# A change to a kernel

A Trainium2 kernel in Tile for eight cores. Each change is traced through the code before it is run; then its result is given, and at the end why.

## The inputs

From the reference program:

~~~python
kernel_name = 'mk_flamingo_gated_d1_seqx_r8_244991'
~~~

The reference program's inputs, by name, type and shape, before any split over the cores:

~~~text
x: bfloat16 [2, 512, 128]
ctx_768: bfloat16 [2, 154, 96]
g_xattn: bfloat16 [1]
g_ffn: bfloat16 [1]
L0_xattn_Wq: bfloat16 [128, 128]
L0_xattn_bq: bfloat16 [128]
L0_xattn_Wk: bfloat16 [96, 128]
L0_xattn_bk: bfloat16 [128]
L0_xattn_Wv: bfloat16 [96, 128]
L0_xattn_bv: bfloat16 [128]
L0_xattn_Wo: bfloat16 [128, 128]
L0_xattn_bo: bfloat16 [128]
L0_ffn_gate_w: bfloat16 [128, 8]
L0_ffn_w1: bfloat16 [8, 128, 512]
L0_ffn_b1: bfloat16 [8, 512]
L0_ffn_w2: bfloat16 [8, 512, 128]
L0_ffn_b2: bfloat16 [8, 128]
~~~

## The kernel

This version passes the check below.

~~~python
from concourse import mybir
BF = mybir.dt.bfloat16
F16 = mybir.dt.float16
F32 = mybir.dt.float32
AF = mybir.ActivationFunctionType
OP = mybir.AluOpType
AX = mybir.AxisListType
ET = mybir.EngineType
def input_shard_spec():
    return {
        "x": ("core_a", ("core_b", "hbm"), None),
        "ctx_768": ("core_a", None, None),
    }
def kernel(tc, ins, outs):
    nc = tc.nc
    out = outs[0]
    pe, dve, act, pool, sp = nc.tensor, nc.vector, nc.scalar, nc.gpsimd, nc.sync
    with tc.sbuf_pool(name="sb", bufs=1) as sb, tc.psum_pool(name="ps", bufs=1) as ps:
        def S(shape, dt, name):
            return sb.tile(shape, dt, name=name)
        def P(shape, dt, name, bank):
            return ps.tile(shape, dt, name=name, offset=bank * 2048)
        ident = S([128, 128], BF, "ident")
        onesb = S([128, 128], BF, "onesb")
        negb = S([128, 128], BF, "negb")
        cmat = S([128, 128], BF, "cmat")
        x_s = S([128, 128], BF, "x_s")
        c_s = S([77, 192], BF, "c_s")
        wk = S([97, 128], BF, "wk")
        wv = S([97, 128], BF, "wv")
        wq = S([128, 128], BF, "wq")
        wo = S([128, 128], BF, "wo")
        bq = S([128, 1], BF, "bq")
        bqf = S([128, 1], F32, "bqf")
        bo = S([128, 1], BF, "bo")
        gw = S([128, 8], BF, "gw")
        g2 = S([128, 2], BF, "g2")
        w1 = S([128, 8, 512], BF, "w1")
        w2 = S([128, 8, 4, 128], BF, "w2")
        b1z = S([128, 512], BF, "b1z")
        b2z = S([128, 128], BF, "b2z")
        eps = S([128, 1], F32, "eps")
        cT = S([97, 256], BF, "cT")
        Vm = S([128, 4, 160], F16, "Vm")
        Vr = S([128, 544], F16, "Vr")
        OM = S([128, 160], F16, "OM")
        OR = S([128, 544], F16, "OR")
        ohP = S([128, 4, 32], F16, "ohP")
        mask = S([128, 4], F32, "mask")
        w1_d = ins["L0_ffn_w1"].rearrange("e d h -> d e h")
        w2_d = ins["L0_ffn_w2"].rearrange("e (p c) d -> p e (c d)", c=4)
        with tc.manual_schedule(engines={ET.PE, ET.Activation, ET.DVE, ET.Pool, ET.SP}):
            act.preload_act_table_set("natural_log_exp_and_others")
            dve.memset(onesb[:], 1.0)
            sp.dma_start(out=x_s[:], in_=ins["x"][0, :, :])
            sp.dma_start(out=wq[:], in_=ins["L0_xattn_Wq"][:, :])
            sp.dma_start(out=c_s[:], in_=ins["ctx_768"][0, :, :].rearrange("(p t) d -> p (t d)", t=2))
            sp.dma_start(out=wk[0:96, :], in_=ins["L0_xattn_Wk"][:, :])
            sp.dma_start(out=wv[0:96, :], in_=ins["L0_xattn_Wv"][:, :])
            sp.dma_start(out=g2[:, 0:1], in_=ins["g_xattn"][:].unsqueeze(0).to_broadcast([128, 1]))
            sp.dma_start(out=g2[:, 1:2], in_=ins["g_ffn"][:].unsqueeze(0).to_broadcast([128, 1]))
            sp.dma_start(out=wo[:], in_=ins["L0_xattn_Wo"][:, :])
            pool.affine_select(ident[:], onesb[:], pattern=[[-1, 128]], compare_op=OP.is_equal, fill=0.0, base=0, channel_multiplier=1)
            pool.dma_start(out=wk[96:97, :], in_=ins["L0_xattn_bk"][:].unsqueeze(0))
            pool.dma_start(out=bq[:], in_=ins["L0_xattn_bq"][:].unsqueeze(1))
            pool.dma_start(out=wv[96:97, :], in_=ins["L0_xattn_bv"][:].unsqueeze(0))
            pool.dma_start(out=gw[:], in_=ins["L0_ffn_gate_w"][:, :])
            pool.dma_start(out=bo[:], in_=ins["L0_xattn_bo"][:].unsqueeze(1))
            dve.memset(b1z[:], 0.0)
            dve.memset(b2z[:], 0.0)
            for g in range(4):
                (sp, pool)[g % 2].dma_start(out=b1z[32 * g : 32 * g + 8, :], in_=ins["L0_ffn_b1"][:, :])
            pool.dma_start(out=b2z[0:8, :], in_=ins["L0_ffn_b2"][:, :])
            for i in range(4):
                e = slice(2 * i, 2 * i + 2)
                sp.dma_start(out=w1[:, e, :], in_=w1_d[:, e, :])
                sp.dma_start(out=w2[:, e, :, :].rearrange("p e c d -> p e (c d)"), in_=w2_d[:, e, :])
            dve.memset(negb[:], -1.0)
            dve.memset(eps[:], 1e-5)
            dve.memset(cT[:], 0.0)
            dve.memset(cT[96:97, 0:128], 1.0)
            dve.memset(cT[96:97, 128:256].rearrange("p (g k) -> p g k", g=4)[:, :, 0:26], 1.0)
            dve.memset(Vm[:], 0.0)
            dve.memset(OM[:], 0.0)
            dve.memset(OM[:].rearrange("p (j f) -> p j f", f=40)[:, :, 0:8], 1.0)
            dve.tensor_reduce(mask[:], ident[:].rearrange("p (q j d) -> p j q d", q=4, j=4), AX.XY, OP.add)
            p_xT = P([128, 128], BF, "p_xT", 0)
            pe.transpose(p_xT[:], x_s[:], ident[:])
            st1 = S([128, 6], F32, "st1")
            ag1 = S([128, 2], F32, "ag1")
            dve.bn_stats(st1[:], x_s[:])
            dve.bn_aggr(ag1[:], st1[:])
            xT = S([128, 128], BF, "xT")
            act.activation(xT[:], p_xT[:], AF.Copy)
            p_cs = P([128, 128], F32, "p_cs", 5)
            pe.matmul(p_cs[:], lhsT=negb[:], rhs=wq[:])
            ln1 = S([128, 1], F32, "ln1")
            rs1 = S([128, 1], F32, "rs1")
            act.activation(ln1[:], ag1[:, 1:2], AF.Ln, bias=eps[:])
            ncs = S([128, 128], F32, "ncs")
            act.activation(ncs[:], p_cs[:], AF.Copy)
            act.activation(rs1[:], ln1[:], AF.Exp, scale=-0.5)
            p_XW = P([128, 128], F32, "p_XW", 3)
            pe.matmul(p_XW[:], lhsT=xT[:], rhs=wq[:])
            p_cT = P([96, 160], BF, "p_cT", 1)
            pe.transpose(p_cT[:, 0:77], c_s[:, 0:96], ident[0:77, 0:77])
            pe.transpose(p_cT[:, 80:157], c_s[:, 96:192], ident[0:77, 0:77])
            XW = S([128, 128], F16, "XW")
            dve.scalar_tensor_tensor(XW[:], ncs[:], ag1[:, 0:1], p_XW[:], OP.mult, OP.add)
            cTv = p_cT[:].rearrange("p (t k) -> p t k", t=2)
            act.activation(cT[0:96, 0:128].rearrange("p (t k) -> p t k", t=2), cTv[:, :, 0:64], AF.Copy)
            dve.tensor_copy(
                cT[0:96, 128:256].rearrange("p (g k) -> p g k", g=4)[:, :, 0:26].rearrange("p g (t k) -> p g t k", t=2),
                cTv[:, :, 64:77].unsqueeze(1).to_broadcast([96, 4, 2, 13]),
            )
            dg1 = S([128, 128], F16, "dg1")
            dve.tensor_scalar(dg1[:], ident[:], rs1[:], None, OP.mult)
            p_K = P([128, 160], F32, "p_K", 2)
            pe.matmul(p_K[:], lhsT=wk[:], rhs=cT[:, 0:160])
            p_Q = P([128, 128], F32, "p_Q", 5)
            pe.matmul(p_Q[:], lhsT=XW[:], rhs=dg1[:])
            p_V = P([128, 256], F32, "p_V", 4)
            pe.matmul(p_V[:, 0:128], lhsT=cT[:, 0:128], rhs=wv[:])
            pe.matmul(p_V[:, 128:256], lhsT=cT[:, 128:256], rhs=wv[:])
            act.activation(bqf[:], bq[:], AF.Copy)
            QT = S([128, 128], F16, "QT")
            act.activation(QT[:], p_Q[:], AF.Identity, bias=bqf[:])
            Km = S([128, 4, 160], F16, "Km")
            for j in range(2):
                dve.tensor_scalar(Km[:, j, :], p_K[:], mask[:, j : j + 1], None, OP.mult)
            dve.tensor_copy(
                Vm[:].rearrange("p q (j f) -> p q j f", f=40)[:, :, :, 0:8],
                p_V[:, 0:128].rearrange("p (q j d) -> p q j d", q=4, j=4),
            )
            for j in range(2, 4):
                dve.tensor_scalar(Km[:, j, :], p_K[:], mask[:, j : j + 1], None, OP.mult)
            dve.memset(Vr[:], 0.0)
            dve.memset(OR[:], 0.0)
            for g in range(4):
                s = slice(32 * g, 32 * g + 32)
                o = Vr[s, :].rearrange("p (c f) -> p c f", f=136)[:, :, 32 * g : 32 * g + 8]
                i = p_V[s, 128 + 32 * g : 160 + 32 * g].rearrange("p (c d) -> p c d", c=4)
                dve.tensor_copy(o, i)
                dve.memset(OR[32 * g : 32 * g + 26, :].rearrange("p (c f) -> p c f", f=136)[:, :, 32 * g : 32 * g + 8], 1.0)
            p_S = P([128, 4, 512], F32, "p_S", 0)
            p_R = P([128, 4, 128], F32, "p_R", 4)
            def scores(j):
                for q in range(4):
                    s = slice(32 * q, 32 * q + 32)
                    pe.matmul(p_S[:, q, 128 * j : 128 * j + 128], lhsT=Km[s, j, 0:128], rhs=QT[s, :])
            scores(0)
            scores(1)
            M = S([128, 264], F16, "M")
            dve.tensor_scalar(cmat[:], ident[:], -1.0 / 128, None, OP.add)
            pool.tensor_copy(M[:, 136:264], ident[:])
            dve.tensor_copy(M[:, 0:128], cmat[:])
            p_oT = P([128, 128], BF, "p_oT", 6)
            pe.transpose(p_oT[:], wo[:], ident[:])
            woT = S([128, 128], BF, "woT")
            dve.tensor_copy(woT[:], p_oT[:])
            p_g = P([128, 8], F32, "p_g", 7)
            pe.matmul(p_g[:], lhsT=cmat[:], rhs=gw[:])
            dve.tensor_copy(M[:, 128:136], p_g[:])
            scores(2)
            for c in range(4):
                for g in range(4):
                    s = slice(32 * g, 32 * g + 32)
                    pe.matmul(p_R[s, c, :], lhsT=Km[s, c, 128:160], rhs=QT[s, :], tile_position=(32 * g, 32 * g))
            scores(3)
            Pm = S([128, 4, 4, 128], BF, "Pm")
            Pr = S([128, 4, 128], BF, "Pr")
            p_O = P([128, 128], F32, "p_O", 5)
            p_Z = P([128, 128], F32, "p_Z", 7)
            sc = float(8 ** -0.5)
            ga = S([128, 2], F32, "ga")
            gsn = S([128, 2], F32, "gsn")
            gt = S([128, 2], F32, "gt")
            ge = S([128, 2], F32, "ge")
            gd = S([128, 2], F32, "gd")
            gr = S([128, 2], F32, "gr")
            gn = S([128, 2], F32, "gn")
            p_wm = P([128, 264], F32, "p_wm", 6)
            WoM = S([128, 264], F16, "WoM")
            p_bo = P([1, 264], F32, "p_bo", 6)
            boM = S([1, 264], F16, "boM")
            for j in (0, 1, 2, 4, 3):
                if j < 4:
                    act.activation(Pm[:, j, :, :], p_S[:, :, 128 * j : 128 * j + 128], AF.Exp, scale=sc)
                    kw = dict(start=j == 0, stop=j == 3, skip_group_check=True)
                    for q in range(4):
                        s = slice(32 * q, 32 * q + 32)
                        pe.matmul(p_Z[s, :], lhsT=OM[:, 32 * j : 32 * j + 32], rhs=Pm[:, j, q, :], **kw)
                    for q in range(4):
                        s = slice(32 * q, 32 * q + 32)
                        pe.matmul(p_O[s, :], lhsT=Vm[:, q, 32 * j : 32 * j + 32], rhs=Pm[:, j, q, :], **kw)
                else:
                    act.activation(Pr[:], p_R[:], AF.Exp, scale=sc)
                    kw = dict(start=False, stop=False, skip_group_check=True)
                    for c in range(4):
                        pe.matmul(p_Z[:], lhsT=OR[:, 128 * c : 128 * c + 128], rhs=Pr[:, c, :], **kw)
                        pe.matmul(p_O[:], lhsT=Vr[:, 128 * c : 128 * c + 128], rhs=Pr[:, c, :], **kw)
                if j == 0:
                    dve.scalar_tensor_tensor(ga[:], g2[:], -1.0, g2[:], OP.mult, OP.max)
                    dve.tensor_scalar(gsn[:], g2[:], 0.0, 2.0, OP.is_ge, OP.mult)
                    pe.matmul(p_wm[:], lhsT=woT[:], rhs=M[:])
                if j == 1:
                    act.activation(ge[:], ga[:], AF.Exp, scale=-2.0)
                    dve.tensor_scalar(gd[:], ge[:], 1.0, None, OP.add)
                    dve.tensor_scalar(gn[:], ge[:], -1.0, 1.0, OP.mult, OP.add)
                    dve.scalar_tensor_tensor(gn[:], gsn[:], -1.0, gn[:], OP.add, OP.mult)
                    dve.reciprocal(gr[:], gd[:])
                    dve.tensor_tensor(gt[:], gn[:], gr[:], OP.mult)
                    dve.tensor_scalar(WoM[:], p_wm[:], gt[:, 0:1], None, OP.mult)
                    pe.matmul(p_bo[:], lhsT=bo[:], rhs=M[:])
                    dve.tensor_scalar(boM[:], p_bo[:], gt[0:1, 0:1], None, OP.mult)
            lnZ = S([128, 128], F32, "lnZ")
            rZ = S([128, 128], F32, "rZ")
            oT = S([128, 128], F16, "oT")
            act.activation(lnZ[:], p_Z[:], AF.Ln)
            act.activation(rZ[:], lnZ[:], AF.Exp, scale=-1.0)
            dve.memset(ohP[:], 0.0)
            dve.tensor_tensor(oT[:], p_O[:], rZ[:], OP.mult)
            p_X = P([128, 264], F32, "p_X", 6)
            pe.matmul(p_X[:], lhsT=xT[:], rhs=M[:], start=True, stop=False)
            pe.matmul(p_X[:], lhsT=onesb[0:1, :], rhs=boM[:], start=False, stop=False)
            pe.matmul(p_X[:], lhsT=oT[:], rhs=WoM[:], start=False, stop=True)
            sq = S([128, 128], F32, "sq")
            ssq = S([128, 1], F32, "ssq")
            ln2 = S([128, 1], F32, "ln2")
            rs2 = S([128, 1], F32, "rs2")
            act.activation(sq[:], p_X[:, 0:128], AF.Square, accum_out=ssq[:])
            act.activation(ln2[:], ssq[:], AF.Ln, scale=1.0 / 128, bias=eps[:])
            act.activation(rs2[:], ln2[:], AF.Exp, scale=-0.5)
            act.preload_act_table_set("gelu_and_others")
            mx = S([128, 1], F32, "mx")
            oh = S([128, 8], F32, "oh")
            mA = S([128, 2], F32, "mA")
            x1 = S([128, 128], F16, "x1")
            dve.tensor_reduce(mx[:], p_X[:, 128:136], AX.X, OP.max)
            dve.tensor_copy(x1[:], p_X[:, 0:128])
            dve.tensor_scalar(oh[:], p_X[:, 128:136], mx[:], None, OP.is_equal)
            dve.tensor_reduce(mA[:], oh[:].rearrange("p (i t) -> p t i", t=2), AX.X, OP.max)
            dve.tensor_copy(ohP[:, :, 0:8], oh[:].unsqueeze(1).to_broadcast([128, 4, 8]))
            dg2 = S([128, 2, 128], F16, "dg2")
            p_oh = P([128, 128], F32, "p_oh", 5)
            pe.matmul(p_oh[:], lhsT=ohP[:].rearrange("p g e -> p (g e)"), rhs=ident[:])
            for t in range(2):
                dve.tensor_scalar(dg2[:, t, :], ident[:], rs2[:], mA[:, t : t + 1], OP.mult, OP.mult)
            p_n = P([128, 2, 128], F32, "p_n", 7)
            pe.matmul(p_n[:], lhsT=x1[:], rhs=dg2[:])
            ohT = S([128, 128], F16, "ohT")
            dve.tensor_copy(ohT[:], p_oh[:])
            xnT = S([128, 2, 128], F16, "xnT")
            dve.tensor_copy(xnT[:], p_n[:])
            b1v = b1z[:].rearrange("p (m c) -> p m c", c=4)
            p_h = [P([128, 4, 128], F32, f"p_h{i}", i) for i in range(4)]
            for c in range(4):
                for i in range(4):
                    s = slice(32 * i, 32 * i + 32)
                    pe.matmul(p_h[i][:, c, :], lhsT=b1v[s, :, c], rhs=ohT[s, :], start=c == 0, stop=False, skip_group_check=True)
            hr = S([128, 1], F32, "hr")
            hx = S([128, 1], F32, "hx")
            dve.tensor_scalar(hr[:], rs2[:], 0.5, None, OP.mult)
            dve.scalar_tensor_tensor(hx[:], mx[:], -1.0, hr[:], OP.mult, OP.mult)
            th = S([128, 8], F32, "th")
            act.activation(th[:], p_X[:, 128:136], AF.Tanh, scale=hr[:], bias=hx[:])
            td = S([128, 8], F32, "td")
            tr = S([128, 8], F32, "tr")
            te = S([128, 8], F32, "te")
            ts = S([128, 1], F32, "ts")
            tw = S([128, 1], F32, "tw")
            Gs = S([128, 8], F32, "Gs")
            sg = S([128, 1], F32, "sg")
            x1r = S([128, 128], F32, "x1r")
            dve.tensor_copy(x1r[:], p_X[:, 136:264])
            dve.tensor_scalar(td[:], th[:], -1.0, 1.0, OP.mult, OP.add)
            dve.reciprocal(tr[:], td[:])
            dve.scalar_tensor_tensor(te[:], th[:], 1.0, tr[:], OP.add, OP.mult)
            dve.tensor_reduce(ts[:], te[:], AX.X, OP.add)
            dve.reciprocal(tw[:], ts[:])
            dve.tensor_tensor(sg[:], tw[:], gt[:, 1:2], OP.mult)
            dve.tensor_scalar(Gs[:], oh[:], sg[:], None, OP.mult)
            h = []
            for i in range(4):
                for t in range(2):
                    w1v = w1[:, 2 * i + t, :].rearrange("p (m c) -> p m c", c=4)
                    for c in range(4):
                        pe.matmul(p_h[i][:, c, :], lhsT=w1v[:, :, c], rhs=xnT[:, t, :], start=False, stop=t == 1 and c == 3, skip_group_check=True)
                hi = S([128, 4, 128], BF, f"h{i}")
                act.activation(hi[:], p_h[i][:], AF.Gelu)
                h.append(hi)
            p_B = P([128, 128], F32, "p_B", 7)
            pe.matmul(p_B[:], lhsT=ohT[:], rhs=b2z[:])
            acc = S([128, 128], F32, "acc0")
            dve.scalar_tensor_tensor(acc[:], p_B[:], sg[:], x1r[:], OP.mult, OP.add)
            ybank = (4, 5, 6, 7)
            for i in range(4):
                for t in range(2):
                    e = 2 * i + t
                    p_Y = P([128, 128], F32, f"p_Y{e}", ybank[e % 4])
                    for c in range(4):
                        pe.matmul(p_Y[:], lhsT=h[i][:, c, :], rhs=w2[:, e, c, :], start=c == 0, stop=c == 3)
                    nacc = S([128, 128], BF, "mine") if e == 7 else S([128, 128], F32, f"acc{e + 1}")
                    dve.scalar_tensor_tensor(nacc[:], p_Y[:], Gs[:, e : e + 1], acc[:], OP.mult, OP.add)
                    acc = nacc
        every = S([128, 1024], BF, "every")
        with tc.collective(replica_groups=[list(range(8))], shared_outs=[every[:]], sems=1) as cc:
            (recv,) = cc.sems
            cc.remote_dma_broadcast_einops(every[:], acc[:], remote_sem=recv, repeat="R (p f) d -> S (R p) (f d)", sizes={"f": 8})
            cc.wait_inc(recv, 16, acquire=[every[:]])
        nc.sync.dma_start(out=out[:, :, :].flatten().rearrange("(p f) -> p f", p=128), in_=every[:])
~~~

## The check

Each version is built for the chip and then run in the instruction-level simulator with its race detector on. The run must end, and the outputs must be finite and agree with the reference within bounds. A version can fail by a data race, a semaphore race, a deadlock, NaN or inf, wrong values, a read of memory that it has not written, or a refusal by the build. The simulator fills memory that was never written with NaN and refuses most reads of bytes that still belong to an earlier tile. Tile gives a tile its slot at its first write; tiles of one tag take their slots in the order in which the code first writes them, while other ready work may be reordered; a deadlock over slots is found when the kernel is built. The race detector takes semaphore waits and drains, with what follows from them, as order. Queue order serves between TensorE's matmuls and transposes, except in the row-tile case below; on another engine it does not order a compute instruction's write after an earlier compute instruction's read, whatever the distance. It also counts as data races, when nothing orders them, two engines on one PSUM bank and 32-partition quadrant, reads included; two matmuls from different row tiles of one tiling mode into one bank and quadrant; and two Pool instructions in which different Q7 cores both read or both write the same 16 partitions, the cores being counted from each operand's start partition. A wait on an engine's compute instruction covers its earlier compute instructions. Most reads of SBUF or PSUM bytes last written under another tensor's name are refused, padding included.

## Change 1, to the kernel above

~~~diff
--- before.py
+++ after.py
@@ -49,6 +49,9 @@
         mask = S([128, 4], F32, "mask")
         w1_d = ins["L0_ffn_w1"].rearrange("e d h -> d e h")
         w2_d = ins["L0_ffn_w2"].rearrange("e (p c) d -> p e (c d)", c=4)
+        Km = [S([128, 160], F16, f"Km{j}") for j in range(4)]
+        Pm = [S([128, 4, 128], BF, f"Pm{j}") for j in range(5)]
+        sc = float(8 ** -0.5)
         with tc.manual_schedule(engines={ET.PE, ET.Activation, ET.DVE, ET.Pool, ET.SP}):
             act.preload_act_table_set("natural_log_exp_and_others")
             dve.memset(onesb[:], 1.0)
@@ -56,18 +59,16 @@
             sp.dma_start(out=wq[:], in_=ins["L0_xattn_Wq"][:, :])
             sp.dma_start(out=c_s[:], in_=ins["ctx_768"][0, :, :].rearrange("(p t) d -> p (t d)", t=2))
             sp.dma_start(out=wk[0:96, :], in_=ins["L0_xattn_Wk"][:, :])
+            sp.dma_start(out=bq[:], in_=ins["L0_xattn_bq"][:].unsqueeze(1))
             sp.dma_start(out=wv[0:96, :], in_=ins["L0_xattn_Wv"][:, :])
             sp.dma_start(out=g2[:, 0:1], in_=ins["g_xattn"][:].unsqueeze(0).to_broadcast([128, 1]))
             sp.dma_start(out=g2[:, 1:2], in_=ins["g_ffn"][:].unsqueeze(0).to_broadcast([128, 1]))
             sp.dma_start(out=wo[:], in_=ins["L0_xattn_Wo"][:, :])
             pool.affine_select(ident[:], onesb[:], pattern=[[-1, 128]], compare_op=OP.is_equal, fill=0.0, base=0, channel_multiplier=1)
             pool.dma_start(out=wk[96:97, :], in_=ins["L0_xattn_bk"][:].unsqueeze(0))
-            pool.dma_start(out=bq[:], in_=ins["L0_xattn_bq"][:].unsqueeze(1))
             pool.dma_start(out=wv[96:97, :], in_=ins["L0_xattn_bv"][:].unsqueeze(0))
             pool.dma_start(out=gw[:], in_=ins["L0_ffn_gate_w"][:, :])
             pool.dma_start(out=bo[:], in_=ins["L0_xattn_bo"][:].unsqueeze(1))
-            dve.memset(b1z[:], 0.0)
-            dve.memset(b2z[:], 0.0)
             for g in range(4):
                 (sp, pool)[g % 2].dma_start(out=b1z[32 * g : 32 * g + 8, :], in_=ins["L0_ffn_b1"][:, :])
             pool.dma_start(out=b2z[0:8, :], in_=ins["L0_ffn_b2"][:, :])
@@ -83,6 +84,7 @@
             dve.memset(Vm[:], 0.0)
             dve.memset(OM[:], 0.0)
             dve.memset(OM[:].rearrange("p (j f) -> p j f", f=40)[:, :, 0:8], 1.0)
+            dve.memset(Vr[:], 0.0)
             dve.tensor_reduce(mask[:], ident[:].rearrange("p (q j d) -> p j q d", q=4, j=4), AX.XY, OP.add)
             p_xT = P([128, 128], BF, "p_xT", 0)
             pe.transpose(p_xT[:], x_s[:], ident[:])
@@ -92,7 +94,7 @@
             dve.bn_aggr(ag1[:], st1[:])
             xT = S([128, 128], BF, "xT")
             act.activation(xT[:], p_xT[:], AF.Copy)
-            p_cs = P([128, 128], F32, "p_cs", 5)
+            p_cs = P([128, 128], F32, "p_cs", 3)
             pe.matmul(p_cs[:], lhsT=negb[:], rhs=wq[:])
             ln1 = S([128, 1], F32, "ln1")
             rs1 = S([128, 1], F32, "rs1")
@@ -100,78 +102,74 @@
             ncs = S([128, 128], F32, "ncs")
             act.activation(ncs[:], p_cs[:], AF.Copy)
             act.activation(rs1[:], ln1[:], AF.Exp, scale=-0.5)
-            p_XW = P([128, 128], F32, "p_XW", 3)
+            p_XW = P([128, 128], F32, "p_XW", 2)
             pe.matmul(p_XW[:], lhsT=xT[:], rhs=wq[:])
             p_cT = P([96, 160], BF, "p_cT", 1)
             pe.transpose(p_cT[:, 0:77], c_s[:, 0:96], ident[0:77, 0:77])
             pe.transpose(p_cT[:, 80:157], c_s[:, 96:192], ident[0:77, 0:77])
             XW = S([128, 128], F16, "XW")
             dve.scalar_tensor_tensor(XW[:], ncs[:], ag1[:, 0:1], p_XW[:], OP.mult, OP.add)
+            dg1 = S([128, 128], F16, "dg1")
+            dve.tensor_scalar(dg1[:], ident[:], rs1[:], None, OP.mult)
             cTv = p_cT[:].rearrange("p (t k) -> p t k", t=2)
             act.activation(cT[0:96, 0:128].rearrange("p (t k) -> p t k", t=2), cTv[:, :, 0:64], AF.Copy)
-            dve.tensor_copy(
+            act.activation(
                 cT[0:96, 128:256].rearrange("p (g k) -> p g k", g=4)[:, :, 0:26].rearrange("p g (t k) -> p g t k", t=2),
                 cTv[:, :, 64:77].unsqueeze(1).to_broadcast([96, 4, 2, 13]),
+                AF.Copy,
             )
-            dg1 = S([128, 128], F16, "dg1")
-            dve.tensor_scalar(dg1[:], ident[:], rs1[:], None, OP.mult)
-            p_K = P([128, 160], F32, "p_K", 2)
+            p_Q = P([128, 128], F32, "p_Q", 5)
+            p_K = P([128, 160], F32, "p_K", 7)
             pe.matmul(p_K[:], lhsT=wk[:], rhs=cT[:, 0:160])
-            p_Q = P([128, 128], F32, "p_Q", 5)
             pe.matmul(p_Q[:], lhsT=XW[:], rhs=dg1[:])
-            p_V = P([128, 256], F32, "p_V", 4)
-            pe.matmul(p_V[:, 0:128], lhsT=cT[:, 0:128], rhs=wv[:])
-            pe.matmul(p_V[:, 128:256], lhsT=cT[:, 128:256], rhs=wv[:])
             act.activation(bqf[:], bq[:], AF.Copy)
             QT = S([128, 128], F16, "QT")
             act.activation(QT[:], p_Q[:], AF.Identity, bias=bqf[:])
-            Km = S([128, 4, 160], F16, "Km")
             for j in range(2):
-                dve.tensor_scalar(Km[:, j, :], p_K[:], mask[:, j : j + 1], None, OP.mult)
-            dve.tensor_copy(
-                Vm[:].rearrange("p q (j f) -> p q j f", f=40)[:, :, :, 0:8],
-                p_V[:, 0:128].rearrange("p (q j d) -> p q j d", q=4, j=4),
-            )
-            for j in range(2, 4):
-                dve.tensor_scalar(Km[:, j, :], p_K[:], mask[:, j : j + 1], None, OP.mult)
-            dve.memset(Vr[:], 0.0)
-            dve.memset(OR[:], 0.0)
-            for g in range(4):
-                s = slice(32 * g, 32 * g + 32)
-                o = Vr[s, :].rearrange("p (c f) -> p c f", f=136)[:, :, 32 * g : 32 * g + 8]
-                i = p_V[s, 128 + 32 * g : 160 + 32 * g].rearrange("p (c d) -> p c d", c=4)
-                dve.tensor_copy(o, i)
-                dve.memset(OR[32 * g : 32 * g + 26, :].rearrange("p (c f) -> p c f", f=136)[:, :, 32 * g : 32 * g + 8], 1.0)
-            p_S = P([128, 4, 512], F32, "p_S", 0)
+                dve.tensor_scalar(Km[j][:], p_K[:], mask[:, j : j + 1], None, OP.mult)
+            p_V = P([128, 256], F32, "p_V", 6)
+            pe.matmul(p_V[:, 0:128], lhsT=cT[:, 0:128], rhs=wv[:])
+            pe.matmul(p_V[:, 128:256], lhsT=cT[:, 128:256], rhs=wv[:])
+            p_SA = P([128, 2, 512], F32, "p_SA", 0)
+            p_SB = P([128, 2, 512], F32, "p_SB", 2)
             p_R = P([128, 4, 128], F32, "p_R", 4)
-            def scores(j):
-                for q in range(4):
-                    s = slice(32 * q, 32 * q + 32)
-                    pe.matmul(p_S[:, q, 128 * j : 128 * j + 128], lhsT=Km[s, j, 0:128], rhs=QT[s, :])
-            scores(0)
-            scores(1)
-            M = S([128, 264], F16, "M")
-            dve.tensor_scalar(cmat[:], ident[:], -1.0 / 128, None, OP.add)
-            pool.tensor_copy(M[:, 136:264], ident[:])
-            dve.tensor_copy(M[:, 0:128], cmat[:])
-            p_oT = P([128, 128], BF, "p_oT", 6)
-            pe.transpose(p_oT[:], wo[:], ident[:])
-            woT = S([128, 128], BF, "woT")
-            dve.tensor_copy(woT[:], p_oT[:])
-            p_g = P([128, 8], F32, "p_g", 7)
-            pe.matmul(p_g[:], lhsT=cmat[:], rhs=gw[:])
-            dve.tensor_copy(M[:, 128:136], p_g[:])
-            scores(2)
-            for c in range(4):
-                for g in range(4):
-                    s = slice(32 * g, 32 * g + 32)
-                    pe.matmul(p_R[s, c, :], lhsT=Km[s, c, 128:160], rhs=QT[s, :], tile_position=(32 * g, 32 * g))
-            scores(3)
-            Pm = S([128, 4, 4, 128], BF, "Pm")
-            Pr = S([128, 4, 128], BF, "Pr")
-            p_O = P([128, 128], F32, "p_O", 5)
-            p_Z = P([128, 128], F32, "p_Z", 7)
-            sc = float(8 ** -0.5)
+            def scores(j0):
+                col = 256 * (j0 // 2)
+                for step in range(2):
+                    for q in range(4):
+                        s = slice(32 * q, 32 * q + 32)
+                        t, j = ((p_SA, j0), (p_SB, j0 + 1))[(q // 2 + step) % 2]
+                        c = col + 128 * (q // 2)
+                        pe.matmul(t[:, q % 2, c : c + 128], lhsT=Km[j][s, 0:128], rhs=QT[s, :])
+            def dummy(n):
+                p_d = P([128, n], F32, f"p_d{dummy.k}", 7)
+                dummy.k += 1
+                pe.matmul(p_d[:], lhsT=onesb[:], rhs=Vm[:].rearrange("p q f -> p (q f)")[:, 0:n])
+            dummy.k = 0
+            p_OZ = P([128, 2, 128], F32, "p_OZ", 5)
+            p_O = p_OZ[:, 0, :]
+            p_Z = p_OZ[:, 1, :]
+            def exp(j):
+                if j < 4:
+                    t = (p_SA, p_SB)[j % 2]
+                    c = 256 * (j // 2)
+                    src = t[:, :, c : c + 256].rearrange("p b (h k) -> p h b k", h=2)
+                    dst = Pm[j][:].rearrange("p (h b) k -> p h b k", b=2)
+                    act.activation(dst, src, AF.Exp, scale=sc)
+                else:
+                    act.activation(Pm[4][:], p_R[:], AF.Exp, scale=sc)
+            def values(j):
+                if j < 4:
+                    for q in range(4):
+                        s = slice(32 * q, 32 * q + 32)
+                        pe.matmul(p_OZ[s, 0, :], lhsT=Vm[:, q, 32 * j : 32 * j + 32], rhs=Pm[j][:, q, :], start=j == 0, stop=j == 3, skip_group_check=True)
+                    for q in range(4):
+                        s = slice(32 * q, 32 * q + 32)
+                        pe.matmul(p_OZ[s, 1, :], lhsT=OM[:, 32 * j : 32 * j + 32], rhs=Pm[j][:, q, :], start=False, stop=j == 3, skip_group_check=True)
+                else:
+                    for c in range(4):
+                        pe.matmul(p_Z, lhsT=OR[:, 128 * c : 128 * c + 128], rhs=Pm[4][:, c, :], start=False, stop=False, skip_group_check=True)
+                        pe.matmul(p_O, lhsT=Vr[:, 128 * c : 128 * c + 128], rhs=Pm[4][:, c, :], start=False, stop=False, skip_group_check=True)
             ga = S([128, 2], F32, "ga")
             gsn = S([128, 2], F32, "gsn")
             gt = S([128, 2], F32, "gt")
@@ -179,51 +177,78 @@
             gd = S([128, 2], F32, "gd")
             gr = S([128, 2], F32, "gr")
             gn = S([128, 2], F32, "gn")
+            M = S([128, 264], F16, "M")
+            woT = S([128, 128], BF, "woT")
+            WoM = S([128, 264], F16, "WoM")
+            boM = S([1, 264], F16, "boM")
+            scores(0)
+            for j in range(2, 4):
+                dve.tensor_scalar(Km[j][:], p_K[:], mask[:, j : j + 1], None, OP.mult)
+            exp(0)
+            dve.tensor_copy(
+                Vm[:].rearrange("p q (j f) -> p q j f", f=40)[:, :, :, 0:8],
+                p_V[:, 0:128].rearrange("p (q j d) -> p q j d", q=4, j=4),
+            )
+            for c in range(4):
+                for g in range(4):
+                    s = slice(32 * g, 32 * g + 32)
+                    pe.matmul(p_R[s, c, :], lhsT=Km[c][s, 128:160], rhs=QT[s, :], tile_position=(32 * g, 32 * g))
+            for g in range(4):
+                s = slice(32 * g, 32 * g + 32)
+                o = Vr[s, :].rearrange("p (c f) -> p c f", f=136)[:, :, 32 * g : 32 * g + 8]
+                i = p_V[s, 128 + 32 * g : 160 + 32 * g].rearrange("p (c d) -> p c d", c=4)
+                dve.tensor_copy(o, i)
+            exp(1)
+            values(0)
+            dummy(256)
+            dve.scalar_tensor_tensor(ga[:], g2[:], -1.0, g2[:], OP.mult, OP.max)
+            dve.tensor_scalar(gsn[:], g2[:], 0.0, 2.0, OP.is_ge, OP.mult)
+            dve.tensor_scalar(cmat[:], ident[:], -1.0 / 128, None, OP.add)
+            dve.memset(OR[:], 0.0)
+            for g in range(4):
+                dve.memset(OR[32 * g : 32 * g + 26, :].rearrange("p (c f) -> p c f", f=136)[:, :, 32 * g : 32 * g + 8], 1.0)
+            exp(4)
+            values(1)
+            scores(2)
+            pool.tensor_copy(M[:, 136:264], ident[:])
+            dve.tensor_copy(M[:, 0:128], cmat[:])
+            p_oT = P([128, 128], BF, "p_oT", 6)
+            pe.transpose(p_oT[:], wo[:], ident[:])
+            dve.tensor_copy(woT[:], p_oT[:])
+            act.activation(ge[:], ga[:], AF.Exp, scale=-2.0)
+            exp(2)
+            values(4)
+            p_g = P([128, 8], F32, "p_g", 6)
+            pe.matmul(p_g[:], lhsT=cmat[:], rhs=gw[:])
+            dve.tensor_copy(M[:, 128:136], p_g[:])
+            dve.tensor_scalar(gd[:], ge[:], 1.0, None, OP.add)
+            dve.tensor_scalar(gn[:], ge[:], -1.0, 1.0, OP.mult, OP.add)
+            dve.reciprocal(gr[:], gd[:])
+            dve.scalar_tensor_tensor(gn[:], gsn[:], -1.0, gn[:], OP.add, OP.mult)
+            dve.tensor_tensor(gt[:], gn[:], gr[:], OP.mult)
+            exp(3)
+            values(2)
             p_wm = P([128, 264], F32, "p_wm", 6)
-            WoM = S([128, 264], F16, "WoM")
-            p_bo = P([1, 264], F32, "p_bo", 6)
-            boM = S([1, 264], F16, "boM")
-            for j in (0, 1, 2, 4, 3):
-                if j < 4:
-                    act.activation(Pm[:, j, :, :], p_S[:, :, 128 * j : 128 * j + 128], AF.Exp, scale=sc)
-                    kw = dict(start=j == 0, stop=j == 3, skip_group_check=True)
-                    for q in range(4):
-                        s = slice(32 * q, 32 * q + 32)
-                        pe.matmul(p_Z[s, :], lhsT=OM[:, 32 * j : 32 * j + 32], rhs=Pm[:, j, q, :], **kw)
-                    for q in range(4):
-                        s = slice(32 * q, 32 * q + 32)
-                        pe.matmul(p_O[s, :], lhsT=Vm[:, q, 32 * j : 32 * j + 32], rhs=Pm[:, j, q, :], **kw)
-                else:
-                    act.activation(Pr[:], p_R[:], AF.Exp, scale=sc)
-                    kw = dict(start=False, stop=False, skip_group_check=True)
-                    for c in range(4):
-                        pe.matmul(p_Z[:], lhsT=OR[:, 128 * c : 128 * c + 128], rhs=Pr[:, c, :], **kw)
-                        pe.matmul(p_O[:], lhsT=Vr[:, 128 * c : 128 * c + 128], rhs=Pr[:, c, :], **kw)
-                if j == 0:
-                    dve.scalar_tensor_tensor(ga[:], g2[:], -1.0, g2[:], OP.mult, OP.max)
-                    dve.tensor_scalar(gsn[:], g2[:], 0.0, 2.0, OP.is_ge, OP.mult)
-                    pe.matmul(p_wm[:], lhsT=woT[:], rhs=M[:])
-                if j == 1:
-                    act.activation(ge[:], ga[:], AF.Exp, scale=-2.0)
-                    dve.tensor_scalar(gd[:], ge[:], 1.0, None, OP.add)
-                    dve.tensor_scalar(gn[:], ge[:], -1.0, 1.0, OP.mult, OP.add)
-                    dve.scalar_tensor_tensor(gn[:], gsn[:], -1.0, gn[:], OP.add, OP.mult)
-                    dve.reciprocal(gr[:], gd[:])
-                    dve.tensor_tensor(gt[:], gn[:], gr[:], OP.mult)
-                    dve.tensor_scalar(WoM[:], p_wm[:], gt[:, 0:1], None, OP.mult)
-                    pe.matmul(p_bo[:], lhsT=bo[:], rhs=M[:])
-                    dve.tensor_scalar(boM[:], p_bo[:], gt[0:1, 0:1], None, OP.mult)
+            pe.matmul(p_wm[:], lhsT=woT[:], rhs=M[:])
+            dve.tensor_scalar(WoM[:], p_wm[:], gt[:, 0:1], None, OP.mult)
+            dummy(128)
+            p_bo = P([1, 264], F32, "p_bo", 7)
+            pe.matmul(p_bo[:], lhsT=bo[:], rhs=M[:])
+            dve.tensor_scalar(boM[:], p_bo[:], gt[0:1, 0:1], None, OP.mult)
+            values(3)
             lnZ = S([128, 128], F32, "lnZ")
             rZ = S([128, 128], F32, "rZ")
             oT = S([128, 128], F16, "oT")
-            act.activation(lnZ[:], p_Z[:], AF.Ln)
+            act.activation(lnZ[:], p_Z, AF.Ln)
             act.activation(rZ[:], lnZ[:], AF.Exp, scale=-1.0)
             dve.memset(ohP[:], 0.0)
-            dve.tensor_tensor(oT[:], p_O[:], rZ[:], OP.mult)
+            dve.tensor_tensor(oT[:], p_O, rZ[:], OP.mult)
             p_X = P([128, 264], F32, "p_X", 6)
             pe.matmul(p_X[:], lhsT=xT[:], rhs=M[:], start=True, stop=False)
             pe.matmul(p_X[:], lhsT=onesb[0:1, :], rhs=boM[:], start=False, stop=False)
+            dummy(512)
             pe.matmul(p_X[:], lhsT=oT[:], rhs=WoM[:], start=False, stop=True)
+            dummy(512)
             sq = S([128, 128], F32, "sq")
             ssq = S([128, 1], F32, "ssq")
             ln2 = S([128, 1], F32, "ln2")
@@ -241,23 +266,27 @@
             dve.tensor_scalar(oh[:], p_X[:, 128:136], mx[:], None, OP.is_equal)
             dve.tensor_reduce(mA[:], oh[:].rearrange("p (i t) -> p t i", t=2), AX.X, OP.max)
             dve.tensor_copy(ohP[:, :, 0:8], oh[:].unsqueeze(1).to_broadcast([128, 4, 8]))
-            dg2 = S([128, 2, 128], F16, "dg2")
-            p_oh = P([128, 128], F32, "p_oh", 5)
+            p_oh = P([128, 128], F32, "p_oh", 4)
             pe.matmul(p_oh[:], lhsT=ohP[:].rearrange("p g e -> p (g e)"), rhs=ident[:])
+            dg2 = [S([128, 128], F16, f"dg2{t}") for t in range(2)]
+            xnT = [S([128, 128], F16, f"xnT{t}") for t in range(2)]
             for t in range(2):
-                dve.tensor_scalar(dg2[:, t, :], ident[:], rs2[:], mA[:, t : t + 1], OP.mult, OP.mult)
-            p_n = P([128, 2, 128], F32, "p_n", 7)
-            pe.matmul(p_n[:], lhsT=x1[:], rhs=dg2[:])
+                dve.tensor_scalar(dg2[t][:], ident[:], rs2[:], mA[:, t : t + 1], OP.mult, OP.mult)
+            p_n = [P([128, 128], F32, f"p_n{t}", (7, 5)[t]) for t in range(2)]
+            for t in range(2):
+                pe.matmul(p_n[t][:], lhsT=x1[:], rhs=dg2[t][:])
             ohT = S([128, 128], F16, "ohT")
             dve.tensor_copy(ohT[:], p_oh[:])
-            xnT = S([128, 2, 128], F16, "xnT")
-            dve.tensor_copy(xnT[:], p_n[:])
+            for t in range(2):
+                dve.tensor_copy(xnT[t][:], p_n[t][:])
             b1v = b1z[:].rearrange("p (m c) -> p m c", c=4)
             p_h = [P([128, 4, 128], F32, f"p_h{i}", i) for i in range(4)]
             for c in range(4):
                 for i in range(4):
-                    s = slice(32 * i, 32 * i + 32)
+                    s = slice(32 * i, 32 * i + 8)
                     pe.matmul(p_h[i][:, c, :], lhsT=b1v[s, :, c], rhs=ohT[s, :], start=c == 0, stop=False, skip_group_check=True)
+            p_B = P([128, 128], F32, "p_B", 4)
+            pe.matmul(p_B[:], lhsT=ohT[0:8, :], rhs=b2z[0:8, :])
             hr = S([128, 1], F32, "hr")
             hx = S([128, 1], F32, "hx")
             dve.tensor_scalar(hr[:], rs2[:], 0.5, None, OP.mult)
@@ -280,29 +309,35 @@
             dve.reciprocal(tw[:], ts[:])
             dve.tensor_tensor(sg[:], tw[:], gt[:, 1:2], OP.mult)
             dve.tensor_scalar(Gs[:], oh[:], sg[:], None, OP.mult)
+            base = S([128, 128], F32, "base")
+            dve.scalar_tensor_tensor(base[:], p_B[:], sg[:], x1r[:], OP.mult, OP.add)
             h = []
             for i in range(4):
                 for t in range(2):
                     w1v = w1[:, 2 * i + t, :].rearrange("p (m c) -> p m c", c=4)
                     for c in range(4):
-                        pe.matmul(p_h[i][:, c, :], lhsT=w1v[:, :, c], rhs=xnT[:, t, :], start=False, stop=t == 1 and c == 3, skip_group_check=True)
+                        pe.matmul(p_h[i][:, c, :], lhsT=w1v[:, :, c], rhs=xnT[t][:], start=False, stop=t == 1 and c == 3, skip_group_check=True)
                 hi = S([128, 4, 128], BF, f"h{i}")
                 act.activation(hi[:], p_h[i][:], AF.Gelu)
                 h.append(hi)
-            p_B = P([128, 128], F32, "p_B", 7)
-            pe.matmul(p_B[:], lhsT=ohT[:], rhs=b2z[:])
-            acc = S([128, 128], F32, "acc0")
-            dve.scalar_tensor_tensor(acc[:], p_B[:], sg[:], x1r[:], OP.mult, OP.add)
-            ybank = (4, 5, 6, 7)
-            for i in range(4):
-                for t in range(2):
-                    e = 2 * i + t
-                    p_Y = P([128, 128], F32, f"p_Y{e}", ybank[e % 4])
-                    for c in range(4):
-                        pe.matmul(p_Y[:], lhsT=h[i][:, c, :], rhs=w2[:, e, c, :], start=c == 0, stop=c == 3)
-                    nacc = S([128, 128], BF, "mine") if e == 7 else S([128, 128], F32, f"acc{e + 1}")
-                    dve.scalar_tensor_tensor(nacc[:], p_Y[:], Gs[:, e : e + 1], acc[:], OP.mult, OP.add)
-                    acc = nacc
+            acc = [base, None]
+            ybank = (5, 7, 6, 4)
+            for e in range(8):
+                p_Y = P([128, 128], F32, f"p_Y{e}", ybank[e % 4])
+                for c in range(4):
+                    pe.matmul(p_Y[:], lhsT=h[e // 2][:, c, :], rhs=w2[:, e, c, :], start=c == 0, stop=c == 3)
+                if e == 6:
+                    both = S([128, 128], F32, "both")
+                    dve.tensor_tensor(both[:], acc[0][:], acc[1][:], OP.add)
+                    acc = [both, None]
+                n = S([128, 128], BF if e == 7 else F32, f"acc{e}")
+                prev = acc[0] if e == 7 else acc[e % 2]
+                if prev is None:
+                    dve.tensor_scalar(n[:], p_Y[:], Gs[:, e : e + 1], None, OP.mult)
+                else:
+                    dve.scalar_tensor_tensor(n[:], p_Y[:], Gs[:, e : e + 1], prev[:], OP.mult, OP.add)
+                acc[0 if e >= 6 else e % 2] = n
+        acc = acc[0]
         every = S([128, 1024], BF, "every")
         with tc.collective(replica_groups=[list(range(8))], shared_outs=[every[:]], sems=1) as cc:
             (recv,) = cc.sems
~~~

### Trace

1. The hunks, in order.
 - Setup: `Km` becomes four tiles, `Pm` five tiles, and `sc` moves up.
 - Loads: the `bq` load moves from Pool to SP. The memsets of `b1z` and `b2z` go. The `Vr` memset moves up.
 - Early PSUM: `p_cs` goes to bank 3, `p_XW` to 2, `p_K` to 7, `p_V` to 6. The strided `cT` copy moves from DVE to ACT.
 - Scores: `p_S` (banks 0-3) is split into `p_SA` (0-1) and `p_SB` (2-3), and `scores(j0)` fills two heads with a two-step rotation.
 - Attention: `p_O` and `p_Z` become halves of `p_OZ` in bank 5. `dummy(n)` matmuls write bank 7. The loop is unrolled as exp/values 0, 1, 4, 2, 3.
 - Gating: `p_bo` goes to bank 7, and `p_oT`, `p_g`, `p_wm` use bank 6.
 - FFN: `p_oh` and `p_B` use bank 4, `p_n` is two tiles (banks 7, 5), the bias matmuls take 8 rows, and the accumulation runs in two chains with `ybank = (5, 7, 6, 4)`.

2. Removed memsets: does any read touch unwritten rows of `b1z` or `b2z`? The DMAs write `b1z[32*g : 32*g+8, :]` and `b2z[0:8, :]`. The bias matmuls now use `s = slice(32 * i, 32 * i + 8)`, and `p_B` uses `ohT[0:8, :]` with `b2z[0:8, :]`. Exactly the written rows are read. The dropped rows were zero, so the values do not change.

3. Early banks. `p_xT` (0) and `p_cT` (1) are read by ACT before `p_SA` is first written. `p_XW` (2) and `p_cs` (3) are consumed by `XW` and `ncs` before `p_SB`, and QT, which the scores need, depends on both. `p_K` (7) is last read by the `Km[2..3]` scalings, printed before `dummy(256)`. `p_V` (6) is last read by the `Vr` copies, before `p_oT`. No earlier tile has a reader printed after its successor's first write, so no slot cycle appears.

4. The ACT copy into `cT` has destination [96,4,2,13] and a broadcast source of the same shape; ACT may read PSUM in bf16 and write SBUF. Row 96 is set by DVE memsets, so all 97 rows of `cT` are written.

5. `scores(0)` by hand, with j0=0 and col=0. The line is `t, j = ((p_SA, j0), (p_SB, j0 + 1))[(q // 2 + step) % 2]`, the target column is `c = col + 128 * (q // 2)`, and the bank within the tile is `q % 2`.
 - step 0: q0 → p_SA, bank 0, col 0, Km0. q1 → p_SA, bank 1, col 0. q2 → p_SB, bank 2, col 128, Km1. q3 → p_SB, bank 3, col 128.
 - step 1: q0 → p_SB, bank 2, col 0, Km1. q1 → p_SB, bank 3, col 0. q2 → p_SA, bank 0, col 128, Km0. q3 → p_SA, bank 1, col 128.
 The operands are `Km[j][s, 0:128]` and `QT[s, :]`, so K=32 and the row tile is 32q. M is 128, so each output covers all four quadrants.

6. Do different row tiles share a bank and quadrant? Yes. Bank 2 receives row tile 64 (step 0, q2) and row tile 0 (step 1, q0). Bank 3 receives row tiles 96 and 32. Bank 0 receives 0 and 64, and bank 1 receives 32 and 96. The earlier code wrote `p_S[:, q, ...]`, so bank q saw row tile q alone.

7. Is there an order between step 0 q2 and step 1 q0? Only q3 of step 0 stands between them. It is another row tile, into bank 3. Step 1 q0 needs Km1 and QT, both already needed by step 0 q2, so no fresh semaphore wait falls there; a wait on DVE or ACT would not cover the earlier matmul anyway. No other engine reads bank 2 between the two. The order left is queue order, which the check does not accept across row tiles. The Trainium skill, on PSUM, says different row tiles may not access one bank at the same time and that software must synchronise them; it reports an error or silently wrong sums when they do.

8. Does the rotation itself help? The columns are disjoint (128:256 against 0:128), but the rule is by bank and quadrant, not by address. The skill's TensorE page says matmuls start and end in program order, yet packed row tiles run concurrently, about 4 ns apart. Step 1 q0 can follow q0 on row tile 0 while q2 is still streaming 128 columns. The rotation spaces the writers by two matmuls and adds no wait. The suspicion stands.

9. `scores(2)` repeats the pattern with col=256. Its first writes to bank 0 follow `exp(0)`'s ACT read of `p_SA`, and that read waited for the earlier matmuls, so the two score calls are separated. The clash inside the call remains.

10. Layout of `exp(j)`: the source `"p b (h k) -> p h b k"` puts q = 2h + b, which matches column half q//2 and bank q%2. Values are right if the writes land.

11. `p_OZ` flags: at j=0 all four `p_OZ[s, 0, :]` use start=True, clearing bank 5 per quadrant. The `p_OZ[s, 1, :]` matmuls then use start=False on clear bits and overwrite. Values 1, 4, 2, 3 accumulate. These contract over 128 rows, so no row tile issue arises. ACT reads `p_Z` and DVE reads `p_O` in one bank, but the DVE multiply needs `rZ`, which follows `lnZ` on ACT.

12. `dummy`: `Vm` is memset and filled before `dummy(256)`; n=512 is 2048 bytes, one bank. `p_bo` is read into `boM` before the `p_X` matmul that precedes `dummy(512)`. `p_n[0]` follows the last dummy on PE.

13. FFN: the bias matmuls put row tile 32i in bank i alone. `p_Y0` to `p_Y3` reuse banks whose readers (`xnT`, `x1r`, tanh, `base`) are printed earlier. In the chains, e=0 starts from `base`, e=1 from None, e=6 adds both, and e=7 ends in bf16 `acc7`. All eight experts are counted once.

14. Weighing: everything else closes. The one fault is steps 5 to 8, the first score group, where two row tiles write one PSUM bank in the same quadrants with only queue order between them. It holds on every schedule, since PE order is fixed. The forecast is a data race reported in `scores(0)`.

Verdict before the run: it fails with a data race (chance of passing: 12 in 100).

### Result

The version failed with a data race.

~~~text
concourse.bass_interp.WorkerRaceCondition: Worker process crashed during simulation: 1 (exit code 1), 2 (exit code 1), 3 (exit code 1), 4 (exit code 1), 5 (exit code 1), 6 (exit code 1), 7 (exit code 1), 8 (exit code 1)
Worker 1 raised bass_rust.PsumBankConflict: PSUM bank conflict (core 0): PE WRITE(p_SB_217) and the earlier PE WRITE(p_SB_217) both use PSUM bank 2, partitions 0-31, and nothing orders them: the earlier instruction is PE instruction #24 and engine PE is only synchronized with PE instructions through #14. PSUM collision: two Tensor Engine matmuls from different row tiles (stationary operands at SBUF partitions 64 and 0, tiling mode 32x128) write the same PSUM bank quadrant (partitions 0-127 and 0-127) without ordering. The PE array runs different row tiles of one tiling mode concurrently; on tr [cut]
Prior Instruction I-233 :  PE Matmult out=[dt.float32@p_SB_217_set+128:[[1024, 128], [1, 128]]] in=[dt.float16@QT_209_set+8192:[[128, 32], [1, 128]], dt.float16@Km1_128_set+10240:[[160, 32], [1, 128]]] start_tensor_calc=True stop_tensor_calc=True tile_size=(32, 128) tile_position=(64, 0) ldweights=False  layer=timed_kernel
Current Instruction I-235 :  PE Matmult out=[dt.float32@p_SB_217_set:[[1024, 128], [1, 128]]] in=[dt.float16@QT_209_set:[[128, 32], [1, 128]], dt.float16@Km1_128_set:[[160, 32], [1, 128]]] start_tensor_calc=True stop_tensor_calc=True tile_size=(32, 128) tile_position=(0, 0) ldweights=False  layer=timed_kernel
Prior Instruction Traceback:
File "kernel.py", line 184, in kernel
scores(0)
File "kernel.py", line 143, in scores
pe.matmul(t[:, q % 2, c : c + 128], lhsT=Km[j][s, 0:128], rhs=QT[s, :])
~~~

## Trying a fix

Steps 5 to 7 found it: in `scores(0)`, I-233 writes `p_SB` from row tile 64 (step 0, q2), I-235 from row tile 0 (step 1, q0), both in bank 2. One repair is to give each row tile its own bank, as `p_S[:, q, ...]` does; rotation adds no wait.

~~~diff
--- before.py
+++ after.py
@@ -131,15 +131,11 @@
             pe.matmul(p_V[:, 0:128], lhsT=cT[:, 0:128], rhs=wv[:])
             pe.matmul(p_V[:, 128:256], lhsT=cT[:, 128:256], rhs=wv[:])
-            p_SA = P([128, 2, 512], F32, "p_SA", 0)
-            p_SB = P([128, 2, 512], F32, "p_SB", 2)
+            p_S = P([128, 4, 512], F32, "p_S", 0)
             p_R = P([128, 4, 128], F32, "p_R", 4)
             def scores(j0):
-                col = 256 * (j0 // 2)
-                for step in range(2):
+                for j in (j0, j0 + 1):
                     for q in range(4):
                         s = slice(32 * q, 32 * q + 32)
-                        t, j = ((p_SA, j0), (p_SB, j0 + 1))[(q // 2 + step) % 2]
-                        c = col + 128 * (q // 2)
-                        pe.matmul(t[:, q % 2, c : c + 128], lhsT=Km[j][s, 0:128], rhs=QT[s, :])
+                        pe.matmul(p_S[:, q, 128 * j : 128 * j + 128], lhsT=Km[j][s, 0:128], rhs=QT[s, :])
             def dummy(n):
                 p_d = P([128, n], F32, f"p_d{dummy.k}", 7)
@@ -152,9 +148,5 @@
             def exp(j):
                 if j < 4:
-                    t = (p_SA, p_SB)[j % 2]
-                    c = 256 * (j // 2)
-                    src = t[:, :, c : c + 256].rearrange("p b (h k) -> p h b k", h=2)
-                    dst = Pm[j][:].rearrange("p (h b) k -> p h b k", b=2)
-                    act.activation(dst, src, AF.Exp, scale=sc)
+                    act.activation(Pm[j][:], p_S[:, :, 128 * j : 128 * j + 128], AF.Exp, scale=sc)
                 else:
                     act.activation(Pm[4][:], p_R[:], AF.Exp, scale=sc)
~~~

Bank q now takes only row tile q, in both score calls, and `exp(j)` reads the matching columns, so the race closes. `p_S` fills the same four banks, 0 to 3. The new risk is `scores(2)` sharing every bank with `exp(1)`: it must wait for that read, which is printed earlier, so no cycle arises. The bank 5 halves and the 8-row bias matmuls, not yet reached, could still hide a fault, but they look sound. Chance of passing: 86 in 100.

The patched version passed the check.

The run confirms that fixed banks remove the race and that no second fault fails the check; the patched version was not run on a chip. The patch cures the fault, since of the score matmuls bank q receives only those of row tile 32q, in both `scores(0)` and `scores(2)`. A bank for each row tile is one repair, not the only one: a real wait between the two writers would also satisfy the rule. It gives up the `p_SA`/`p_SB` split: each `exp(j)` with j below 4 now reads all four banks.

## Why change 1 failed

The rule is in the message and in the Trainium skill's PSUM page: different row tiles of one tiling mode may not write one bank and quadrant unsynchronised, even in disjoint columns. Before the change no wait protected these lines; the index q in `p_S[:, q, ...]` did, by giving each row tile a bank of its own.

A chip would be exposed too. The skill reports error 1004 for such writes at 4 or more fp32 columns, and these have 128. This exact spacing on a chip is not run.

The trace in hindsight. The forecast before the first run was right. Steps 5 to 7 decided it: the hand run of the loop, the list of banks against row tiles, and the finding of queue order alone. Step 8's point, that spacing by two matmuls adds no wait, is borne out by the message.

Beyond this fault and its repeat in `scores(2)` (step 9), the trace named no other. The patched version keeps the lines of steps 2, 4, 11, 12 and 13 and passes, which agrees with closing them, though no run tested them alone.

To carry over. When a change repacks row-tiled matmuls (here K=32 at partitions 32q) into PSUM, list the row tile against bank and quadrant for each write. Two different row tiles of one tiling mode need a real wait or an explicit drain between their writes to one bank and quadrant, whatever the columns or the spacing in the queue; in different banks or quadrants they need none.
